# Attention recurrence: prediction matmul moved onto the PE-transposed key, with a new state layout, reordered PE/ACT/DVE steps and a fully unrolled step loop

A Trainium2 kernel in raw Bass, reviewed for correctness before it was run.

## The reference

~~~python
import numpy as np
import jax
import jax.numpy as jnp
def _softmax(x, axis=-1):
    return jax.nn.softmax(x, axis=axis)
def _gelu(x):
    return jax.nn.gelu(x, approximate=True)
def _silu(x):
    return jax.nn.silu(x)
def _sigmoid(x):
    return jax.nn.sigmoid(x)
def _layernorm(x, axis=-1, eps=1e-05):
    m = jnp.mean(x, axis=axis, keepdims=True)
    v = jnp.var(x, axis=axis, keepdims=True)
    return (x - m) / jnp.sqrt(v + eps)
def _scatter_add(tgt, idx, src, axis=0):
    return tgt.at[idx].add(src)
def _segment_sum(src, seg, n):
    return jax.ops.segment_sum(src, seg, n)
kernel_name = 'mk_sandwich_d1_jaxref_r2_46a774'
def setup_inputs(seed: int=0):
    np.random.seed(seed)
    _w = jnp.asarray
    def _L0_attn_setup():
        import jax, jax.numpy as jnp
        import numpy as np
        from jax import lax
        B, T, D, H = (4, 2048, 512, 16)
        d = D // H
        key = jax.random.key(seed)
        k0, k1, k2, k3, k4 = jax.random.split(key, 5)
        s = 1.0 / np.sqrt(D)
        x = jax.random.normal(k0, (B, T, D), dtype=jnp.float32)
        Wv = jax.random.normal(k1, (D, D), dtype=jnp.float32) * s
        Wo = jax.random.normal(k2, (D, D), dtype=jnp.float32) * s
        Wg = jax.random.normal(k3, (H, D), dtype=jnp.float32) * s
        Wb = jax.random.normal(k4, (H, D), dtype=jnp.float32) * s
        return {'x': x, 'Wv': Wv, 'Wo': Wo, 'Wg': Wg, 'Wb': Wb}
    _L0_attn_in = _L0_attn_setup()
    def _L0_ffn_setup():
        import jax, jax.numpy as jnp
        import numpy as np
        LN_EPS = 0.001
        EPS = 1e-05
        QB = 128.0
        def ste_round(x):
            return x + jax.lax.stop_gradient(jnp.round(x) - x)
        key = jax.random.key(seed)
        k1, k2 = jax.random.split(key)
        x = jax.random.normal(k1, (4, 4096, 512), dtype=jnp.float32)
        weight = jax.random.normal(k2, (512, 512), dtype=jnp.float32) * 0.02
        ln_gamma = jnp.ones((512,), dtype=jnp.float32)
        ln_beta = jnp.zeros((512,), dtype=jnp.float32)
        return {'x': x, 'weight': weight, 'ln_gamma': ln_gamma, 'ln_beta': ln_beta}
    _L0_ffn_in = _L0_ffn_setup()
    _d = {'L0_attn_x': _L0_attn_in['x'], 'L0_attn_Wv': _L0_attn_in['Wv'], 'L0_attn_Wo': _L0_attn_in['Wo'], 'L0_attn_Wg': _L0_attn_in['Wg'], 'L0_attn_Wb': _L0_attn_in['Wb'], 'L0_ffn_weight': _L0_ffn_in['weight'], 'L0_ffn_ln_gamma': _L0_ffn_in['ln_gamma'], 'L0_ffn_ln_beta': _L0_ffn_in['ln_beta']}
    _x0 = _d['L0_attn_x']
    _d['L0_attn_x'] = jax.random.normal(jax.random.fold_in(jax.random.key(seed), 1), (4, 4096, 512), dtype=_x0.dtype)
    del _x0
    return _d
def reference(L0_attn_x, L0_attn_Wv, L0_attn_Wo, L0_attn_Wg, L0_attn_Wb, L0_ffn_weight, L0_ffn_ln_gamma, L0_ffn_ln_beta):
    def _L0_attn_ref(x, Wv, Wo, Wg, Wb):
        import jax, jax.numpy as jnp
        import numpy as np
        from jax import lax
        B, T, D, H = (4, 2048, 512, 16)
        d = D // H
        Bb, Tt, Dd = x.shape
        dd = Dd // H
        rk = x.reshape(Bb, Tt, H, dd)
        rk = rk / jnp.maximum(jnp.linalg.norm(rk, axis=-1, keepdims=True), 1e-12)
        wk = jnp.pad(rk[:, :-1], ((0, 0), (1, 0), (0, 0), (0, 0)))
        v = (x @ Wv.T).reshape(Bb, Tt, H, dd)
        gate = jax.nn.sigmoid(x @ Wg.T)
        beta = jax.nn.sigmoid(x @ Wb.T)
        def step(S, inp):
            rk_t, wk_t, v_t, g_t, b_t = inp
            pred = jnp.einsum('bhk,bhkd->bhd', wk_t, S)
            err = (v_t - pred) * b_t[..., None]
            S = S + wk_t[..., None] * err[..., None, :]
            o = jnp.einsum('bhk,bhkd->bhd', rk_t, S) * g_t[..., None]
            return (S, o)
        to_time = lambda a: jnp.moveaxis(a, 1, 0)
        xs = (to_time(rk), to_time(wk), to_time(v), to_time(gate), to_time(beta))
        S0 = jnp.zeros((Bb, H, dd, dd), x.dtype)
        _, out = lax.scan(step, S0, xs)
        out = jnp.moveaxis(out, 0, 1).reshape(Bb, Tt, Dd)
        return out @ Wo.T
    def _L0_ffn_ref(x, weight, ln_gamma, ln_beta):
        import jax, jax.numpy as jnp
        import numpy as np
        LN_EPS = 0.001
        EPS = 1e-05
        QB = 128.0
        def ste_round(x):
            return x + jax.lax.stop_gradient(jnp.round(x) - x)
        mu = jnp.mean(x, axis=-1, keepdims=True)
        var = jnp.var(x, axis=-1, keepdims=True)
        xn = (x - mu) * jax.lax.rsqrt(var + LN_EPS) * ln_gamma + ln_beta
        beta = jnp.mean(jnp.abs(weight))
        w_q = jnp.clip(ste_round(weight / (beta + EPS)), -1.0, 1.0)
        gamma = jnp.max(jnp.abs(xn))
        xq = jnp.clip(xn * QB / gamma, -QB + EPS, QB - EPS)
        y = jnp.einsum('bsd,du->bsu', xq, w_q)
        return y * (gamma * beta / QB)
    x = L0_attn_x
    x = x + _layernorm(_L0_attn_ref(_layernorm(x, axis=-1), L0_attn_Wv, L0_attn_Wo, L0_attn_Wg, L0_attn_Wb), axis=-1)
    x = x + _layernorm(_L0_ffn_ref(_layernorm(x, axis=-1), L0_ffn_weight, L0_ffn_ln_gamma, L0_ffn_ln_beta), axis=-1)
    return x
_drawn_inputs = setup_inputs
def setup_inputs(seed=0):
    import zlib
    import numpy as np
    out = dict(_drawn_inputs(seed))
    spreads = {'L0_ffn_ln_gamma': (1.0, 0.2), 'L0_ffn_ln_beta': (0.0, 0.1)}
    factors = {}
    for name, (base, spread) in spreads.items():
        noise = np.random.default_rng([zlib.crc32(name.encode()), seed]).standard_normal(out[name].shape)
        drawn = base * np.exp(spread * noise) if base else spread * noise
        out[name] = jnp.asarray(drawn.astype(out[name].dtype))
    for name, factor in factors.items():
        out[name] = (out[name] * factor).astype(out[name].dtype)
    return out
~~~

## The kernel before

This version passed the check below.

Parts that the change does not touch are left out, as marked.

~~~python
from contextlib import ExitStack
import concourse.bass as bass
from concourse import mybir
ALU = mybir.AluOpType
ACT = mybir.ActivationFunctionType
AX_X = mybir.AxisListType.X
F32 = mybir.dt.float32
F16 = mybir.dt.float16
I32 = mybir.dt.int32
RMAX = bass.bass_isa.ReduceOp.max
RADD = bass.bass_isa.ReduceOp.add
P = 128
B, T, D, H = 4, 4096, 512, 16
HD = D // H
C = P // B
KB = D // P
HB = P // HD
NT = T // C
BODY = 8
HALF = C // 2
LN_EPS = 1e-5
FFN_LN_EPS = 1e-3
QB, Q_EPS = 128.0, 1e-5
NORM2_MIN = 1e-24
LN_SHIFT = 40
G = 4
NG = NT // G
PARTS3 = ((0, 0), (0, 1), (1, 0))
def setup(nc, io, k):
    with ExitStack() as ctx:
        def sb(name, shape, dt=F32):
            return ctx.enter_context(nc.sbuf_tensor(name, shape, dt))
        def sem(name):
            return ctx.enter_context(nc.semaphore(name))
# ... lines 35 to 51 left out
        banks = [ctx.enter_context(nc.psum_tensor(f"sbank{i}", [P, D], F32)) for i in range(2)]
# ... lines 53 to 98 left out
        def _(pe):
# ... lines 100 to 111 left out
            for kb in range(KB):
                last = pe.transpose(banks[0][:, 2 * H * kb:2 * H * kb + 2 * H],
                                    raw_g[:, P * kb:P * kb + P], k["ident"][0:2 * H, 0:2 * H])
            last.then_inc(turned, 1)
            pe.wait_ge(loaded["rows"], 32)
            pe.transpose(banks[1][:, 0:2 * KB], gb_rows[:, :], k["ident"][0:2 * KB, 0:2 * KB]).then_inc(turned, 1)
        @block.scalar
        def _(act):
            act.wait_ge(scale_s, 4)
            for n, (name, kb) in enumerate(turns):
                act.wait_ge(turned, n + 1)
                c = names.index(name)
                nc.scalar.activation(wt[name][:, kb, :], banks[n % 2][:, :], ACT.Identity,
                                     scale=down[:, c:c + 1]).then_inc(scaled, 1)
            act.wait_ge(turned, len(turns) + 1)
            nc.scalar.activation(wt_g[:, :, :].rearrange("p k n -> p (k n)"), banks[0][:, 0:KB * 2 * H], ACT.Identity,
                                 scale=down[:, 2:3]).then_inc(scaled, 1)
            act.wait_ge(turned, len(turns) + 2)
            nc.scalar.activation(k["gb_cols"][:, :], banks[1][:, 0:2 * KB], ACT.Copy).then_inc(rows_s, 1)
            act.wait_ge(rows_s, 1)
        @block.vector
        def _(dve):
            for c, n in enumerate(("v", "o")):
                dve.wait_ge(loaded[n], 16)
                dve.tensor_reduce(top[:, c:c + 1], raw[n][:, :, :].rearrange("p k n -> p (k n)"), AX_X, ALU.max,
                                  apply_absolute_value=True).then_inc(top_s, 1)
            dve.memset(top[:, 2:3], 0.0).then_inc(pad_s, 1)
            dve.wait_ge(pad_s, 1)
            dve.wait_ge(loaded["g"], 32)
            dve.tensor_reduce(top[0:2 * H, 2:3], raw_g[:, :], AX_X, ALU.max, apply_absolute_value=True).then_inc(top_s, 2)
            dve.wait_ge(loaded["f"], 16)
            dve.tensor_reduce(top[:, 3:4], raw["f"][:, :, :].rearrange("p k n -> p (k n)"), AX_X, ALU.add,
                              apply_absolute_value=True).then_inc(top_s, 1)
            dve.wait_ge(all_s, 2)
            dve.tensor_scalar(top_floor[:, :], top_all[:, :], 1e-30, None, ALU.max).then_inc(scale_s, 1)
            dve.wait_ge(scale_s, 1)
            dve.tensor_scalar(pow2[:, :].bitcast(I32), top_floor[:, :].bitcast(I32), 0x7F800000, None,
                              ALU.bitwise_and).then_inc(scale_s, 1)
            dve.wait_ge(scale_s, 2)
            dve.tensor_scalar(unit[:, :], pow2[:, :], 2.0, None, ALU.mult).then_inc(scale_s, 1)
            dve.wait_ge(scale_s, 3)
            dve.reciprocal(down[:, :], unit[:, :]).then_inc(scale_s, 1)
# ... lines 154 to 158 left out
            dve.tensor_scalar(k["gate_unit"][:, :], unit[:, 2:3], -1.0, None, ALU.mult)
            dve.tensor_scalar(k["w_mean"][:, :], top_all[:, 3:4], 1.0 / (D * D), None, ALU.mult).then_inc(thr_s, 1)
            dve.wait_ge(thr_s, 1)
            dve.tensor_scalar(thr[:, 0:1], k["w_mean"][:, :], Q_EPS, 0.5, ALU.add, ALU.mult).then_inc(thr_s, 1)
            dve.tensor_scalar(thr[:, 1:2], k["w_mean"][:, :], Q_EPS, -0.5, ALU.add, ALU.mult).then_inc(thr_s, 1)
            dve.wait_ge(thr_s, 3)
            dve.tensor_scalar(above[:, :, :], raw["f"][:, :, :], thr[:, 0:1], None, ALU.is_gt).then_inc(cmp_s, 1)
            dve.tensor_scalar(below[:, :, :], raw["f"][:, :, :], thr[:, 1:2], None, ALU.is_lt).then_inc(cmp_s, 1)
            dve.wait_ge(cmp_s, 2)
            dve.tensor_tensor(k["wq"][:, :, :], above[:, :, :], below[:, :, :], ALU.subtract).then_inc(wq_s, 1)
            dve.wait_ge(scaled, len(turns) + 1)
            dve.tensor_reduce(wo_sum[:, :], wt["o"][:, :, :], AX_X, ALU.add).then_inc(wo_summed, 1)
            dve.wait_ge(wo_summed, 1)
            dve.tensor_scalar(wo_mean[:, :], wo_sum[:, :], -1.0 / D, None, ALU.mult).then_inc(wo_meaned, 1)
            dve.wait_ge(wo_meaned, 1)
            for kb in range(KB):
# ... lines 175 to 185 left out
LAG_LOAD = 12
LAG_STATS = 11
LAG_VAR = 10
LAG_XHAT = 9
LAG_TURN = 9
LAG_NORM = 8
LAG_V = 7
LAG_GRAM = 6
LAG_OUT = -1
LAG_Y = -2
LAG_RES = -3
LAG_STATS2 = -4
LAG_Z = -5
LAG_MAX = -6
FIRST, LAST = -LAG_LOAD, NT - 1 - LAG_MAX
def attention(nc, io, k):
    with ExitStack() as ctx:
        def sb(name, shape, dt=F32):
            return ctx.enter_context(nc.sbuf_tensor(name, shape, dt))
        def bank(name):
            return ctx.enter_context(nc.psum_tensor(name, [P, D], F32))
        def sem(name):
            return ctx.enter_context(nc.semaphore(name))
# ... lines 209 to 221 left out
        rn0 = sb("rn0", [P, 2, H])
        rn_t = sb("rn_t", [P, 2, H])
        rn = sb("rn", [P, 2, H])
        val = sb("val", [P, 8, D])
        g_exp = sb("g_exp", [P, 2, 2 * H])
        g_den = sb("g_den", [P, 2 * H])
        gates = sb("gates", [P, 8, 2 * H])
        gate = sb("gate", [P, 8, H])
        key = sb("key", [P, 2, D])
        key_t = sb("key_t", [P, 8, H, C])
        kt = sb("kt", [P, 2, KB, P])
        kbd = sb("kbd", [P, 2, HB, KB, P])
        key_b = sb("key_b", [P, 8, D])
        b_mask = sb("b_mask", [P, C, H])
        gram = sb("gram", [P, C, H])
        m_t = sb("m_t", [P, C, 2, H])
        sys = sb("sys", [P, 2, C, C])
        t_t = sb("t_t", [P, 2, C, 2, H])
        rhs = sb("rhs", [P, 2, D])
        err = sb("err", [P, 2, D])
# ... lines 242 to 258 left out
        MULT = 2 * P
        x_loaded = [sem(f"x_loaded{i}") for i in range(4)]
        res_loaded = [sem(f"res_loaded{i}") for i in range(4)]
        x1_stored = [sem(f"x1_stored{i}") for i in range(4)]
        kbd_loaded = [sem(f"kbd_loaded{i}") for i in range(2)]
        gate_done = [sem(f"gate_done{i}") for i in range(8)]
        elim_mult = [sem(f"elim_mult{i}") for i in range(2)]
        elim_prod = [sem(f"elim_prod{i}") for i in range(2)]
        elim_done = [sem(f"elim_done{i}") for i in range(2)]
        names = """first_gate ln_sums ln_mean ln_var ln_veps ln_rstd ln_scale xhat_done sq_done xt_psum xt_hi xt_lo
            ss_sum ss_done ln_done rn0_done rn_sq rn_half rn_done v_psum g_psum v_done gexp_done gden_done gates_done gate_moved
            key_done keyt_done kt_psum kt_done kbd_zero keyb_done bmask_done gram_psum gram_done mt_done
            sys_done diag_done tt_done
            pred_psum rhs_done err_psum err_done s_psum state_done
            pred_done o_done ot_psum ot_hi ot_lo y_psum
            y_var y_veps y_rstd x1_done
            z_mean z_var z_gain z_veps z_rstd z_scale z_done z_kept
            max_done min_done""".split()
        s = {n: sem(n) for n in names}
        def spread(a):
            return a.unsqueeze(2).to_broadcast([P, H, HD])
        def heads(a):
            return a.rearrange("p (h e) -> p h e", h=H)
        def on(base, step, lag):
# ... lines 283 to 286 left out
        def times(base, many, more):
            return more if base is None else base * many + more
        def wait(eng, semaphore, count):
            if not isinstance(count, int) or count > 0:
                eng.wait_ge(semaphore, count)
        def quads(base, step, lag):
            return times(base, BODY // 4, (step + lag) // 4)
        def halves(base, step, lag):
            return times(base, BODY // 2, (step + lag) // 2)
        def eights(base, step, lag):
            return times(base, BODY // 8, (step + lag) // 8)
        def run(eng, step):
            turns = (NT - LAG_LOAD) // BODY
            for j in range(FIRST, BODY):
                step(None, j)
            with eng.Fori(1, turns) as base:
                for i in range(BODY):
                    step(base, i)
            for j in range(turns * BODY, LAST + 1):
                step(None, j)
        def later(l, part):
            def at(ring):
                return xt[:, ring % 4, part, :, :].rearrange("p k (b t) -> p k b t", b=B)
            return (at(l + 3)[:, :, :, C - 1:C], at(l)[:, :, :, 0:C - 1],
                    ps_xt[:, :].rearrange("p (k b t) -> p k b t", k=KB, b=B))
        block = ctx.enter_context(nc.Block())
        def rows(t, base, step, lag):
            return t[:, bass.ds(times(base, BODY * C, (step + lag) * C), C), :]
# ... lines 315 to 317 left out
        def _(sp):
            def step(base, j):
                n, l, live = on(base, j, LAG_LOAD)
                if live:
                    wait(sp, s["xhat_done"], n - 3)
                    wait(sp, s["sq_done"], n - 3)
                    wait(sp, s["ln_sums"], n - 3)
                    sp.dma_start(tile(x_in, l % 4), rows(io["x"], base, j, LAG_LOAD)).then_inc(x_loaded[l % 4], 16)
                n, l, live = on(base, j, LAG_GRAM)
                if live:
# ... lines 328 to 331 left out
                        sp.wait_ge(s["first_gate"], 1)
                    sp.dma_start(gate[0:P:C, l, :], gates[C - 1:P:C, (l - 1) % 8, H:2 * H]).then_inc(gate_done[l], 16)
                n, l, live = on(base, j, LAG_V)
                if live:
                    if isinstance(n, int) and n == 0:
                        sp.wait_ge(s["kbd_zero"], 1)
                    wait(sp, s["kt_done"], n + 1)
                    for i in range(HB):
                        sp.dma_start(kbd[HD * i:HD * i + HD, l % 2, i, :, :],
                                     kt[HD * i:HD * i + HD, l % 2, :, :]).then_inc(kbd_loaded[l % 2], 16)
                n, l, live = on(base, j, 0)
                if live:
                    wait(sp, s["x1_done"], n - 3)
                    sp.dma_start(tile(x_res, l % 4), rows(io["x"], base, j, 0)).then_inc(res_loaded[l % 4], 16)
                n, l, live = on(base, j, LAG_STATS2)
                if live:
                    wait(sp, s["x1_done"], n + 1)
                    sp.dma_start(k["x1_dram"][bass.ds(n, 1), :, :].rearrange("a p d -> (a p) d"),
                                 x1[:, l % 4, :]).then_inc(x1_stored[l % 4], 16)
            run(sp, step)
            for i in range(4):
                sp.wait_ge(x1_stored[i], 16 * NT // 4)
        @block.gpsimd
        def _(pool):
            pool.memset(state[:, 0, :], 0.0).then_inc(s["state_done"], 1)
            pool.memset(kbd[:, :, :, :, :], 0.0).then_inc(s["kbd_zero"], 1)
            pool.memset(gates[:, BODY - 1, :], 0.0).then_inc(s["first_gate"], 1)
            def step(base, j):
                n, l, live = on(base, j, LAG_XHAT)
# ... lines 361 to 375 left out
                n, l, live = on(base, j, LAG_STATS)
                if live:
                    wait(pool, s["ln_sums"], n + 1)
                    wait(pool, s["ln_var"], n - 3)
                    pool.tensor_tensor(ln_mean[:, l % 4, :], ln_sum[:, l % 2:l % 2 + 1].to_broadcast([P, 2]), k["mean_scales"][:, :],
                                       ALU.mult).then_inc(s["ln_mean"], 1)
                n, l, live = on(base, j, LAG_V)
                if live:
                    wait(pool, s["rn_done"], n + 1)
                    wait(pool, s["keyt_done"], n - 1)
                    wait(pool, s["kt_psum"], n - 1)
                    wait(pool, s["keyb_done"], n - 1)
                    pool.tensor_tensor(heads(key[:, l % 2, :]), heads(x_hat[:, l % 4, :]), spread(rn[:, l % 2, :]),
                                       ALU.mult).then_inc(s["key_done"], 1)
                n, l, live = on(base, j, LAG_GRAM)
                if live:
                    wait(pool, s["gates_done"], n + 1)
                    wait(pool, s["mt_done"], n)
                    wait(pool, s["s_psum"], n - 7)
                    beta = gates[:, l, 0:H]
                    pool.tensor_tensor(b_mask[:, :, :], beta.unsqueeze(1).to_broadcast([P, C, H]),
                                       k["neg_mask"][:, :].unsqueeze(2).to_broadcast([P, C, H]), ALU.mult).then_inc(s["bmask_done"], 1)
                    pool.tensor_tensor(heads(key_b[:, l, :]), heads(key[:, l % 2, :]), spread(beta),
                                       ALU.mult).then_inc(s["keyb_done"], 1)
                n, l, live = on(base, j, LAG_RES)
                if live:
# ... lines 402 to 422 left out
                if live:
                    wait(pool, s["gram_done"], n + 1)
                    wait(pool, s["bmask_done"], n + 1)
                    wait(pool, s["sys_done"], times(base, BODY // 2, (j + LAG_GRAM) // 2))
                    pool.tensor_tensor(m_t[:, :, l % 2, :], gram[:, :, :], b_mask[:, :, :], ALU.mult).then_inc(s["mt_done"], 1)
                n, l, live = on(base, j, 0)
                if live:
                    wait(pool, s["pred_done"], n + 1)
                    wait(pool, s["ot_psum"], n - 1)
                    wait(pool, gate_done[l], eights(base, j, 0) * 16 + 16)
                    pool.tensor_tensor(heads(o_g[:, l % 2, :]), heads(pred[:, :]), spread(gate[:, l, :]),
                                       ALU.mult).then_inc(s["o_done"], 1)
            run(pool, step)
        @block.scalar
        def _(act):
            def step(base, j):
                n, l, live = on(base, j, LAG_STATS)
                if live:
                    act.wait_ge(x_loaded[l % 4], quads(base, j, LAG_STATS) * 16 + 16)
                    wait(act, s["ln_sums"], n)
                    wait(act, s["ln_mean"], n - 1)
                    nc.scalar.activation(unread["ln", "sum"][:, :], x_in[:, l % 4, :], ACT.Copy,
# ... lines 445 to 467 left out
                if live:
                    wait(act, s["ln_scale"], n + 1)
                    act.wait_ge(x_loaded[l % 4], quads(base, j, LAG_XHAT) * 16 + 16)
                    wait(act, s["xt_psum"], n - 3)
                    wait(act, s["key_done"], n - 3)
                    sc = ln_sc[:, l % 2, :]
                    nc.scalar.activation(x_hat[:, l % 4, :], x_in[:, l % 4, :], ACT.Identity,
                                         scale=sc[:, 0:1], bias=sc[:, 1:2]).then_inc(s["xhat_done"], 1)
                    wait(act, s["ss_sum"], n - 1)
                    nc.scalar.activation(x_sq[:, l % 2, :], x_in[:, l % 4, :], ACT.Square,
                                         scale=sc[:, 0:1], bias=sc[:, 1:2]).then_inc(s["sq_done"], 1)
                n, l, live = on(base, j, LAG_NORM)
                if live:
                    wait(act, s["ss_done"], n + 1)
                    wait(act, s["rn0_done"], n)
                    nc.scalar.activation(ss_ln[:, :], ss[:, l % 2, :], ACT.Ln, scale=float(2 ** LN_SHIFT)).then_inc(s["ln_done"], 1)
                    wait(act, s["ln_done"], n + 1)
                    wait(act, s["rn_done"], n - 1)
# ... lines 486 to 488 left out
                if live:
# ... lines 490 to 494 left out
                    nc.scalar.activation(z[:, l % 2, :], x1[:, l % 4, :], ACT.Identity,
                                         scale=sc[:, 0:1], bias=sc[:, 1:2]).then_inc(s["z_done"], 1)
                n, l, live = on(base, j, LAG_GRAM)
                if live:
                    wait(act, s["gram_psum"], n + 1)
                    wait(act, s["mt_done"], n)
                    nc.scalar.activation(gram[:, :, :].rearrange("p i h -> p (i h)"), ps_gram[:, :], ACT.Copy).then_inc(s["gram_done"], 1)
                n, l, live = on(base, j, LAG_V)
                if live:
                    wait(act, s["v_psum"], n + 1)
                    wait(act, s["o_done"], n - 7)
                    wait(act, s["rhs_done"], n - 7)
                    nc.scalar.activation(val[:, l, :], ps_v[:, :], ACT.Copy).then_inc(s["v_done"], 1)
                n, l, live = on(base, j, 0)
                if live:
                    wait(act, s["err_psum"], n + 1)
                    wait(act, s["s_psum"], n - 1)
                    nc.scalar.activation(err[:, l % 2, :], ps_chain[:, :], ACT.Copy).then_inc(s["err_done"], 1)
                n, l, live = on(base, j, LAG_OUT)
                if live:
                    wait(act, s["ot_psum"], n + 1)
                    wait(act, s["y_psum"], n - 1)
                    nc.scalar.activation(ot[:, l % 2, 0, :, :].rearrange("p k t -> p (k t)"), ps_ot[:, :],
                                         ACT.Copy).then_inc(s["ot_hi"], 1)
                n, l, live = on(base, j, LAG_TURN)
                if live:
                    wait(act, s["xt_psum"], n + 1)
                    wait(act, s["g_psum"], n - 3)
                    last, most, src = later(l, 0)
                    nc.scalar.activation(last, src[:, :, :, 0:1], ACT.Copy)
                    nc.scalar.activation(most, src[:, :, :, 1:C], ACT.Copy).then_inc(s["xt_hi"], 1)
                n, l, live = on(base, j, LAG_V)
                if live:
                    wait(act, s["g_psum"], n + 1)
                    wait(act, s["gden_done"], n - 1)
                    nc.scalar.activation(g_exp[:, l % 2, :], ps_g[:, 0:2 * H], ACT.Exp,
                                         scale=k["gate_unit"][:, 0:1]).then_inc(s["gexp_done"], 1)
                n, l, live = on(base, j, 0)
                if live:
                    wait(act, s["s_psum"], n + 1)
                    wait(act, s["pred_psum"], n)
                    nc.scalar.activation(state[:, (l + 1) % 2, :], ps_s[:, :], ACT.Copy).then_inc(s["state_done"], 1)
                n, l, live = on(base, j, LAG_V)
                if live:
                    wait(act, s["kt_psum"], n + 1)
                    wait(act, s["gram_psum"], n - 1)
                    nc.scalar.activation(kt[:, l % 2, :, :].rearrange("p k t -> p (k t)"), ps_v[:, :],
                                         ACT.Copy).then_inc(s["kt_done"], 1)
            nc.scalar.preload_act_table_set("natural_log_exp_and_others")
            run(act, step)
        @block.vector
        def _(dve):
            def pair(base, j, ahead):
                q = j // 2 + ahead
                return times(base, BODY // 2, q), base is not None or 0 <= q < NT // 2, q % 2, times(base, BODY // 4, q // 2)
            def systems(base, j):
                q, live, r, _ = pair(base, j, 2)
                if live and j % 2 == 0:
                    wait(dve, s["mt_done"], q * 2 + 2)
                    wait(dve, s["tt_done"], q - 1)
                    dve.transpose(sys[:, r, :, :], m_t[:, :, :, :].rearrange("p i a h -> p i (a h)")).then_inc(s["sys_done"], 1)
# ... lines 556 to 565 left out
            def multipliers(base, j):
                lo, hi = columns(j)
                for (q, live, r, before), lo, hi in ((pair(base, j, 1), lo + HALF - 1, hi + HALF - 1), (pair(base, j, 2), lo, hi)):
# ... lines 569 to 574 left out
                    dve.tensor_copy(factors(r, lo, lo, hi), sys[:, r, lo + 1:C, lo:hi]).then_inc(elim_mult[r], 1)
            def solve(base, j, part):
                lo, hi = columns(j)
                mine = range(lo + (hi - lo) * part // 3, lo + (hi - lo) * (part + 1) // 3)
# ... lines 579 to 608 left out
            def step(base, j):
                n, l, live = on(base, j, 0)
                if live:
                    wait(dve, s["pred_psum"], n + 1)
                    wait(dve, s["v_done"], n + 1)
                    wait(dve, s["err_psum"], n - 1)
                    dve.tensor_tensor(rhs[:, l % 2, :], val[:, l, :], ps_chain[:, :], ALU.subtract).then_inc(s["rhs_done"], 1)
                systems(base, j)
                diagonal(base, j)
# ... lines 618 to 626 left out
                if k_live:
                    wait(dve, s["sq_done"], m + 1)
                    wait(dve, s["ss_done"], m)
                    dve.tensor_reduce(ss_raw[:, :], heads(x_sq[:, k_l % 2, :]), AX_X, ALU.add).then_inc(s["ss_sum"], 1)
                if live:
                    wait(dve, s["rn_sq"], n + 1)
# ... lines 633 to 635 left out
                if k_live:
                    wait(dve, s["ss_sum"], m + 1)
                    wait(dve, s["ln_done"], m - 1)
                    wait(dve, s["rn_half"], m - 1)
                    dve.tensor_scalar(ss[:, k_l % 2, :], ss_raw[:, :], NORM2_MIN, None, ALU.max).then_inc(s["ss_done"], 1)
                if live:
                    wait(dve, s["rn_half"], n + 1)
                    wait(dve, s["key_done"], n - 1)
                    dve.scalar_tensor_tensor(out=rn[:, l % 2, :], in0=t[:, 1, :], scalar=1.5, in1=y,
                                             op0=ALU.add, op1=ALU.mult).then_inc(s["rn_done"], 1)
# ... lines 646 to 670 left out
                if live:
                    wait(dve, s["err_done"], n + 1)
                    wait(dve, s["o_done"], n)
                    dve.tensor_tensor(pred[:, :], val[:, l, :], ps_chain[:, :], ALU.subtract).then_inc(s["pred_done"], 1)
                n, l, live = on(base, j, LAG_TURN)
                if live:
                    wait(dve, s["xt_hi"], n + 1)
                    wait(dve, s["g_psum"], n - 3)
                    (last_hi, most_hi, src), (last, most, _) = later(l, 0), later(l, 1)
                    dve.tensor_tensor(last, src[:, :, :, 0:1], last_hi, ALU.subtract)
                    dve.tensor_tensor(most, src[:, :, :, 1:C], most_hi, ALU.subtract).then_inc(s["xt_lo"], 1)
                n, l, live = on(base, j, LAG_V)
                if live:
                    wait(dve, s["key_done"], n + 1)
                    wait(dve, s["pred_psum"], n - 7)
                    wait(dve, s["gram_psum"], n - 7)
                    dve.transpose(key_t[:, l, :, :], heads(key[:, l % 2, :])).then_inc(s["keyt_done"], 1)
                n, l, live = on(base, j, LAG_V)
                if live:
                    wait(dve, s["gexp_done"], n + 1)
                    wait(dve, s["gates_done"], n)
                    dve.tensor_scalar(g_den[:, :], g_exp[:, l % 2, :], 1.0, None, ALU.add).then_inc(s["gden_done"], 1)
                if live:
                    wait(dve, s["gden_done"], n + 1)
                    wait(dve, gate_done[(l + 1) % 8], eights(base, j, LAG_V + 1) * 16)
                    wait(dve, s["keyb_done"], n - 7)
                    wait(dve, s["o_done"], n - 7)
                    dve.reciprocal(gates[:, l, :], g_den[:, :]).then_inc(s["gates_done"], 1)
                solve(base, j, 2)
                solved(base, j)
            run(dve, step)
        @block.tensor
        def _(pe):
            def blocks():
                for h in range(H):
                    for b in range(B):
                        yield h, slice(C * b, C * b + C), slice(HD * h, HD * h + HD)
            def chain_ready(base, j):
                n, l, live = on(base, j, 0)
                if live:
                    wait(pe, s["pred_done"], n)
                    wait(pe, s["state_done"], n + 1)
                    wait(pe, s["keyt_done"], n + 1)
            def error_ready(base, j):
                n, l, live = on(base, j, 0)
                if live:
                    wait(pe, s["tt_done"], times(base, BODY // 2, j // 2 + 1))
                    wait(pe, s["rhs_done"], n + 1)
            def gram_ready(base, j):
                n, l, live = on(base, j, LAG_GRAM)
                if live:
                    wait(pe, s["xt_lo"], upto(times(base, BODY, j + LAG_TURN)))
                    wait(pe, kbd_loaded[l % 2], halves(base, j, LAG_GRAM) * (16 * HB) + 16 * HB)
            def update_ready(base, j):
                n, l, live = on(base, j, 0)
                if live:
                    wait(pe, s["keyb_done"], n + 1)
                    wait(pe, s["err_done"], n + 1)
            def project(out, lhs, weights, steps):
                for i in steps:
                    kb, (a, w) = i // 3, PARTS3[i % 3]
                    last = pe.matmul(out, lhs[:, a, kb, :], weights[:, w, kb, :], start=(i == 0), stop=(i == 3 * KB - 1))
                return last
            WHOLE = 3 * KB
            PART = WHOLE // 2
            def step(base, j):
                n, l, live = on(base, j, 0)
                if live:
                    if not on(base, j - 1, LAG_Y)[2]:
                        chain_ready(base, j)
                    for h, q, e in blocks():
                        last = pe.matmul(ps_chain[q, e], key_t[q, l, h, :], state[q, l % 2, e], start=True, stop=True)
                    last.then_inc(s["pred_psum"], 1)
                v, v_l, v_live = on(base, j, LAG_V)
                if v_live:
                    wait(pe, s["kt_done"], v)
                    wait(pe, s["xt_lo"], upto(v + 2))
                    project(ps_v[:, :], xt[:, v_l % 4], k["wv"], range(PART - 1))
                gram_ready(base, j)
                if v_live:
                    project(ps_v[:, :], xt[:, v_l % 4], k["wv"], range(PART - 1, PART))
                n, l, live = on(base, j, LAG_GRAM)
                if live:
                    for g in range(KB):
                        for b in range(B):
                            q = slice(C * b, C * b + C)
                            out = ps_gram[q, :].rearrange("p (i h) -> p h i", h=H)[:, HB * g:HB * g + HB, :]
                            last = pe.matmul(out, kt[:, l % 2, g, q], kbd[:, l % 2, :, g, q], start=True, stop=True)
                    last.then_inc(s["gram_psum"], 1)
                if v_live:
                    project(ps_v[:, :], xt[:, v_l % 4], k["wv"], range(PART, WHOLE - 1))
                error_ready(base, j)
                if v_live:
                    project(ps_v[:, :], xt[:, v_l % 4], k["wv"], range(WHOLE - 1, WHOLE)).then_inc(s["v_psum"], 1)
                n, l, live = on(base, j, 0)
                if live:
                    for h, q, e in blocks():
                        last = pe.matmul(ps_chain[q, e], t_t[q, l // 2 % 2, :, l % 2, h], rhs[q, l % 2, e], start=True, stop=True)
                    last.then_inc(s["err_psum"], 1)
                n, l, live = on(base, j, LAG_OUT)
                if live:
                    wait(pe, s["ot_lo"], n)
                    wait(pe, s["o_done"], n + 1)
                    for kb in range(KB):
                        last = pe.transpose(ps_ot[:, P * kb:P * kb + P], o_g[:, l % 2, P * kb:P * kb + P], k["ident"][:, :])
                    last.then_inc(s["ot_psum"], 1)
                n, l, live = on(base, j, LAG_TURN)
                if live:
                    wait(pe, s["gram_done"], upto(times(base, BODY, j + LAG_GRAM + 1)))
                    if not on(base, j, LAG_GRAM)[2]:
                        wait(pe, s["xt_lo"], n)
                    wait(pe, s["xhat_done"], n + 1)
                    for kb in range(KB):
                        last = pe.transpose(ps_xt[:, P * kb:P * kb + P], x_hat[:, l % 4, P * kb:P * kb + P], k["ident"][:, :])
                    last.then_inc(s["xt_psum"], 1)
                if v_live:
                    wait(pe, s["v_done"], v + 1)
                    project(ps_g[:, 0:2 * H], xt[:, v_l % 4], k["wgb"], range(WHOLE)).then_inc(s["g_psum"], 1)
                y, y_l, y_live = on(base, j, LAG_Y)
                if y_live:
                    wait(pe, s["x1_done"], y)
                    wait(pe, s["ot_lo"], y + 1)
                    project(ps_y[:, :], ot[:, y_l % 2], k["wo"], range(PART - 1))
                update_ready(base, j)
                if y_live:
                    project(ps_y[:, :], ot[:, y_l % 2], k["wo"], range(PART - 1, PART))
                n, l, live = on(base, j, 0)
                if live:
                    for h, q, e in blocks():
                        last = pe.matmul(ps_s[q, e], key_b[q, l, e], err[q, l % 2, e],
                                         start=(isinstance(n, int) and n == 0 and h == 0), stop=True, skip_group_check=True)
                    last.then_inc(s["s_psum"], 1)
                if v_live:
                    wait(pe, s["key_done"], v + 1)
                    wait(pe, s["gexp_done"], v + 1)
                    for kb in range(KB):
                        last = pe.transpose(ps_v[:, P * kb:P * kb + P], key[:, v_l % 2, P * kb:P * kb + P], k["ident"][:, :])
                    last.then_inc(s["kt_psum"], 1)
                if y_live:
                    project(ps_y[:, :], ot[:, y_l % 2], k["wo"], range(PART, WHOLE - 1))
                    chain_ready(base, j + 1)
                    project(ps_y[:, :], ot[:, y_l % 2], k["wo"], range(WHOLE - 1, WHOLE)).then_inc(s["y_psum"], 1)
            run(pe, step)
FLAG_LOAD = 5
FLAG_Z = 3
FLAG_T = 2
FLAG_CLIP = 1
FBODY = 8
def feed_forward(nc, io, k):
    with ExitStack() as ctx:
        def sb(name, shape, dt=F32):
            return ctx.enter_context(nc.sbuf_tensor(name, shape, dt))
        def sem(name):
            return ctx.enter_context(nc.semaphore(name))
# ... lines 825 to 848 left out
        ps_z = [ctx.enter_context(nc.psum_tensor(f"ps_z{i}", [P, G * P], F32)) for i in range(KB)]
        ps_f = [ctx.enter_context(nc.psum_tensor(f"ps_f{i}", [P, D], F32)) for i in range(G)]
# ... lines 851 to 854 left out
        s = {n: sem(n) for n in names}
        def run(eng, step):
            for j in range(-FLAG_LOAD, FBODY):
                step(None, j)
# ... lines 859 to 863 left out
        def on(base, step, lag):
            g = step + lag if base is None else base * FBODY + (step + lag)
            return g, (step + lag) % FBODY, not isinstance(g, int) or 0 <= g < NG
        def wait(eng, semaphore, count):
            if not isinstance(count, int) or count > 0:
                eng.wait_ge(semaphore, count)
        block = ctx.enter_context(nc.Block())
        @block.sync
# ... lines 872 to 918 left out
        def _(act):
            act.wait_ge(s["f_gb"], 1)
            def inputs(base, j, blocks):
                g, r, live = on(base, j, FLAG_T)
                for kb in blocks if live else ():
                    act.wait_ge(s["f_zt"], g * KB + (kb + 1))
                    if kb == 0:
                        wait(act, s["f_clip"], g)
                    nc.scalar.activation(u[:, kb, :], ps_z[kb][:, :], ACT.Identity, scale=gb[:, kb:kb + 1],
                                         bias=gb[:, KB + kb:KB + kb + 1]).then_inc(s["f_u"], 1)
            def outputs(base, j, lag, q):
                g, r, live = on(base, j, lag)
# ... lines 931 to 1049 left out
def build(nc, x, Wv, Wo, Wg, Wb, Wf, gamma, beta, out):
    io = dict(x=x, Wv=Wv, Wo=Wo, Wg=Wg, Wb=Wb, Wf=Wf, gamma=gamma, beta=beta, out=out)
    with ExitStack() as ctx:
        def sb(name, shape, dt=F32):
            return ctx.enter_context(nc.sbuf_tensor(name, shape, dt))
        k = dict(
# ... lines 1056 to 1064 left out
            x1_dram=nc.dram_tensor("x1_scratch", (NT, P, D), F32).ap(),
# ... lines 1066 to 1069 left out
_INS = ["L0_attn_x", "L0_attn_Wv", "L0_attn_Wo", "L0_attn_Wg", "L0_attn_Wb", "L0_ffn_weight", "L0_ffn_ln_gamma", "L0_ffn_ln_beta"]
def kernel(**inputs):
# ... lines 1072 to 1077 left out
    for name in _INS:
        a = _np.ascontiguousarray(inputs[name])
        arrays[f"in_{name}"] = a
        args.append(nc.dram_tensor(f"in_{name}", a.shape, _mybir.dt.from_np(a.dtype), kind="ExternalInput").ap())
    out = nc.dram_tensor("out_0", (B, T, D), F32, kind="ExternalOutput").ap()
# ... lines 1083 to 1086 left out
~~~

## The change

The VectorE transpose of the key (`key_t`) is dropped. The prediction matmul now takes the PE-transposed copy `kt`, which already exists for the Gram matrix and grows to an eight-slot ring. The state is laid out with the head within its group on the partition quadrant and (group, batch) on the columns, and `turned_blocks` walks row and column tiles diagonally. The key transpose, gate projection, state copy and last elimination part are reordered, and the dynamic loop becomes a plain Python loop over all steps.

~~~diff
--- before.py
+++ after.py
@@ -227,10 +227,9 @@
         g_den = sb("g_den", [P, 2 * H])
         gates = sb("gates", [P, 8, 2 * H])
         gate = sb("gate", [P, 8, H])
         key = sb("key", [P, 2, D])
-        key_t = sb("key_t", [P, 8, H, C])
-        kt = sb("kt", [P, 2, KB, P])
+        kt = sb("kt", [P, 8, KB, P])
         kbd = sb("kbd", [P, 2, HB, KB, P])
         key_b = sb("key_b", [P, 8, D])
         b_mask = sb("b_mask", [P, C, H])
         gram = sb("gram", [P, C, H])
@@ -266,9 +265,9 @@
         elim_prod = [sem(f"elim_prod{i}") for i in range(2)]
         elim_done = [sem(f"elim_done{i}") for i in range(2)]
         names = """first_gate ln_sums ln_mean ln_var ln_veps ln_rstd ln_scale xhat_done sq_done xt_psum xt_hi xt_lo
             ss_sum ss_done ln_done rn0_done rn_sq rn_half rn_done v_psum g_psum v_done gexp_done gden_done gates_done gate_moved
-            key_done keyt_done kt_psum kt_done kbd_zero keyb_done bmask_done gram_psum gram_done mt_done
+            key_done kt_psum kt_done kbd_zero keyb_done bmask_done gram_psum gram_done mt_done
             sys_done diag_done tt_done
             pred_psum rhs_done err_psum err_done s_psum state_done
             pred_done o_done ot_psum ot_hi ot_lo y_psum
             y_var y_veps y_rstd x1_done
@@ -294,16 +293,10 @@
         def halves(base, step, lag):
             return times(base, BODY // 2, (step + lag) // 2)
         def eights(base, step, lag):
             return times(base, BODY // 8, (step + lag) // 8)
-        def run(eng, step):
-            turns = (NT - LAG_LOAD) // BODY
-            for j in range(FIRST, BODY):
-                step(None, j)
-            with eng.Fori(1, turns) as base:
-                for i in range(BODY):
-                    step(base, i)
-            for j in range(turns * BODY, LAST + 1):
+        def run(step):
+            for j in range(FIRST, LAST + 1):
                 step(None, j)
         def later(l, part):
             def at(ring):
                 return xt[:, ring % 4, part, :, :].rearrange("p k (b t) -> p k b t", b=B)
@@ -337,9 +330,9 @@
                         sp.wait_ge(s["kbd_zero"], 1)
                     wait(sp, s["kt_done"], n + 1)
                     for i in range(HB):
                         sp.dma_start(kbd[HD * i:HD * i + HD, l % 2, i, :, :],
-                                     kt[HD * i:HD * i + HD, l % 2, :, :]).then_inc(kbd_loaded[l % 2], 16)
+                                     kt[HD * i:HD * i + HD, l, :, :]).then_inc(kbd_loaded[l % 2], 16)
                 n, l, live = on(base, j, 0)
                 if live:
                     wait(sp, s["x1_done"], n - 3)
                     sp.dma_start(tile(x_res, l % 4), rows(io["x"], base, j, 0)).then_inc(res_loaded[l % 4], 16)
@@ -347,9 +340,9 @@
                 if live:
                     wait(sp, s["x1_done"], n + 1)
                     sp.dma_start(k["x1_dram"][bass.ds(n, 1), :, :].rearrange("a p d -> (a p) d"),
                                  x1[:, l % 4, :]).then_inc(x1_stored[l % 4], 16)
-            run(sp, step)
+            run(step)
             for i in range(4):
                 sp.wait_ge(x1_stored[i], 16 * NT // 4)
         @block.gpsimd
         def _(pool):
@@ -381,9 +374,8 @@
                                        ALU.mult).then_inc(s["ln_mean"], 1)
                 n, l, live = on(base, j, LAG_V)
                 if live:
                     wait(pool, s["rn_done"], n + 1)
-                    wait(pool, s["keyt_done"], n - 1)
                     wait(pool, s["kt_psum"], n - 1)
                     wait(pool, s["keyb_done"], n - 1)
                     pool.tensor_tensor(heads(key[:, l % 2, :]), heads(x_hat[:, l % 4, :]), spread(rn[:, l % 2, :]),
                                        ALU.mult).then_inc(s["key_done"], 1)
@@ -431,9 +423,9 @@
                     wait(pool, s["ot_psum"], n - 1)
                     wait(pool, gate_done[l], eights(base, j, 0) * 16 + 16)
                     pool.tensor_tensor(heads(o_g[:, l % 2, :]), heads(pred[:, :]), spread(gate[:, l, :]),
                                        ALU.mult).then_inc(s["o_done"], 1)
-            run(pool, step)
+            run(step)
         @block.scalar
         def _(act):
             def step(base, j):
                 n, l, live = on(base, j, LAG_STATS)
@@ -524,25 +516,26 @@
                     nc.scalar.activation(last, src[:, :, :, 0:1], ACT.Copy)
                     nc.scalar.activation(most, src[:, :, :, 1:C], ACT.Copy).then_inc(s["xt_hi"], 1)
                 n, l, live = on(base, j, LAG_V)
                 if live:
+                    wait(act, s["kt_psum"], n + 1)
+                    wait(act, s["gram_psum"], n - 7)
+                    wait(act, s["pred_psum"], n - 7)
+                    nc.scalar.activation(kt[:, l, :, :].rearrange("p k t -> p (k t)"), ps_v[:, :],
+                                         ACT.Copy).then_inc(s["kt_done"], 1)
+                n, l, live = on(base, j, 0)
+                if live:
+                    wait(act, s["s_psum"], n + 1)
+                    wait(act, s["pred_psum"], n)
+                    nc.scalar.activation(state[:, (l + 1) % 2, :], ps_s[:, :], ACT.Copy).then_inc(s["state_done"], 1)
+                n, l, live = on(base, j, LAG_V)
+                if live:
                     wait(act, s["g_psum"], n + 1)
                     wait(act, s["gden_done"], n - 1)
                     nc.scalar.activation(g_exp[:, l % 2, :], ps_g[:, 0:2 * H], ACT.Exp,
                                          scale=k["gate_unit"][:, 0:1]).then_inc(s["gexp_done"], 1)
-                n, l, live = on(base, j, 0)
-                if live:
-                    wait(act, s["s_psum"], n + 1)
-                    wait(act, s["pred_psum"], n)
-                    nc.scalar.activation(state[:, (l + 1) % 2, :], ps_s[:, :], ACT.Copy).then_inc(s["state_done"], 1)
-                n, l, live = on(base, j, LAG_V)
-                if live:
-                    wait(act, s["kt_psum"], n + 1)
-                    wait(act, s["gram_psum"], n - 1)
-                    nc.scalar.activation(kt[:, l % 2, :, :].rearrange("p k t -> p (k t)"), ps_v[:, :],
-                                         ACT.Copy).then_inc(s["kt_done"], 1)
             nc.scalar.preload_act_table_set("natural_log_exp_and_others")
-            run(act, step)
+            run(step)
         @block.vector
         def _(dve):
             def pair(base, j, ahead):
                 q = j // 2 + ahead
@@ -678,14 +671,9 @@
                     wait(dve, s["g_psum"], n - 3)
                     (last_hi, most_hi, src), (last, most, _) = later(l, 0), later(l, 1)
                     dve.tensor_tensor(last, src[:, :, :, 0:1], last_hi, ALU.subtract)
                     dve.tensor_tensor(most, src[:, :, :, 1:C], most_hi, ALU.subtract).then_inc(s["xt_lo"], 1)
-                n, l, live = on(base, j, LAG_V)
-                if live:
-                    wait(dve, s["key_done"], n + 1)
-                    wait(dve, s["pred_psum"], n - 7)
-                    wait(dve, s["gram_psum"], n - 7)
-                    dve.transpose(key_t[:, l, :, :], heads(key[:, l % 2, :])).then_inc(s["keyt_done"], 1)
+                solve(base, j, 2)
                 n, l, live = on(base, j, LAG_V)
                 if live:
                     wait(dve, s["gexp_done"], n + 1)
                     wait(dve, s["gates_done"], n)
@@ -695,23 +683,29 @@
                     wait(dve, gate_done[(l + 1) % 8], eights(base, j, LAG_V + 1) * 16)
                     wait(dve, s["keyb_done"], n - 7)
                     wait(dve, s["o_done"], n - 7)
                     dve.reciprocal(gates[:, l, :], g_den[:, :]).then_inc(s["gates_done"], 1)
-                solve(base, j, 2)
                 solved(base, j)
-            run(dve, step)
+            run(step)
         @block.tensor
         def _(pe):
             def blocks():
                 for h in range(H):
                     for b in range(B):
                         yield h, slice(C * b, C * b + C), slice(HD * h, HD * h + HD)
+            def turned_blocks():
+                for g in range(KB):
+                    for turn in range(HB):
+                        for i in range(HB):
+                            b, h = (i + turn) % B, HB * g + i
+                            yield (g, b, h, slice(HD * i, HD * i + HD), slice(C * b, C * b + C), slice(HD * h, HD * h + HD),
+                                   slice(HD * (B * g + b), HD * (B * g + b) + HD))
             def chain_ready(base, j):
                 n, l, live = on(base, j, 0)
                 if live:
                     wait(pe, s["pred_done"], n)
                     wait(pe, s["state_done"], n + 1)
-                    wait(pe, s["keyt_done"], n + 1)
+                    wait(pe, s["kt_done"], n + 1)
             def error_ready(base, j):
                 n, l, live = on(base, j, 0)
                 if live:
                     wait(pe, s["tt_done"], times(base, BODY // 2, j // 2 + 1))
@@ -737,14 +731,14 @@
                 n, l, live = on(base, j, 0)
                 if live:
                     if not on(base, j - 1, LAG_Y)[2]:
                         chain_ready(base, j)
-                    for h, q, e in blocks():
-                        last = pe.matmul(ps_chain[q, e], key_t[q, l, h, :], state[q, l % 2, e], start=True, stop=True)
+                    for g, b, h, r, q, e, f in turned_blocks():
+                        last = pe.matmul(ps_chain[q, e], kt[r, l, g, q], state[r, l % 2, f], start=True, stop=True)
                     last.then_inc(s["pred_psum"], 1)
                 v, v_l, v_live = on(base, j, LAG_V)
                 if v_live:
-                    wait(pe, s["kt_done"], v)
+                    wait(pe, s["gexp_done"], v)
                     wait(pe, s["xt_lo"], upto(v + 2))
                     project(ps_v[:, :], xt[:, v_l % 4], k["wv"], range(PART - 1))
                 gram_ready(base, j)
                 if v_live:
@@ -754,9 +748,9 @@
                     for g in range(KB):
                         for b in range(B):
                             q = slice(C * b, C * b + C)
                             out = ps_gram[q, :].rearrange("p (i h) -> p h i", h=H)[:, HB * g:HB * g + HB, :]
-                            last = pe.matmul(out, kt[:, l % 2, g, q], kbd[:, l % 2, :, g, q], start=True, stop=True)
+                            last = pe.matmul(out, kt[:, l, g, q], kbd[:, l % 2, :, g, q], start=True, stop=True)
                     last.then_inc(s["gram_psum"], 1)
                 if v_live:
                     project(ps_v[:, :], xt[:, v_l % 4], k["wv"], range(PART, WHOLE - 1))
                 error_ready(base, j)
@@ -783,10 +777,13 @@
                     for kb in range(KB):
                         last = pe.transpose(ps_xt[:, P * kb:P * kb + P], x_hat[:, l % 4, P * kb:P * kb + P], k["ident"][:, :])
                     last.then_inc(s["xt_psum"], 1)
                 if v_live:
+                    wait(pe, s["key_done"], v + 1)
                     wait(pe, s["v_done"], v + 1)
-                    project(ps_g[:, 0:2 * H], xt[:, v_l % 4], k["wgb"], range(WHOLE)).then_inc(s["g_psum"], 1)
+                    for kb in range(KB):
+                        last = pe.transpose(ps_v[:, P * kb:P * kb + P], key[:, v_l % 2, P * kb:P * kb + P], k["ident"][:, :])
+                    last.then_inc(s["kt_psum"], 1)
                 y, y_l, y_live = on(base, j, LAG_Y)
                 if y_live:
                     wait(pe, s["x1_done"], y)
                     wait(pe, s["ot_lo"], y + 1)
@@ -795,23 +792,20 @@
                 if y_live:
                     project(ps_y[:, :], ot[:, y_l % 2], k["wo"], range(PART - 1, PART))
                 n, l, live = on(base, j, 0)
                 if live:
-                    for h, q, e in blocks():
-                        last = pe.matmul(ps_s[q, e], key_b[q, l, e], err[q, l % 2, e],
-                                         start=(isinstance(n, int) and n == 0 and h == 0), stop=True, skip_group_check=True)
+                    for g, b, h, r, q, e, f in turned_blocks():
+                        last = pe.matmul(ps_s[r, f], key_b[q, l, e], err[q, l % 2, e],
+                                         start=(isinstance(n, int) and n == 0 and b == h), stop=True, skip_group_check=True)
                     last.then_inc(s["s_psum"], 1)
                 if v_live:
-                    wait(pe, s["key_done"], v + 1)
-                    wait(pe, s["gexp_done"], v + 1)
-                    for kb in range(KB):
-                        last = pe.transpose(ps_v[:, P * kb:P * kb + P], key[:, v_l % 2, P * kb:P * kb + P], k["ident"][:, :])
-                    last.then_inc(s["kt_psum"], 1)
+                    wait(pe, s["kt_done"], v + 1)
+                    project(ps_g[:, 0:2 * H], xt[:, v_l % 4], k["wgb"], range(WHOLE)).then_inc(s["g_psum"], 1)
                 if y_live:
                     project(ps_y[:, :], ot[:, y_l % 2], k["wo"], range(PART, WHOLE - 1))
                     chain_ready(base, j + 1)
                     project(ps_y[:, :], ot[:, y_l % 2], k["wo"], range(WHOLE - 1, WHOLE)).then_inc(s["y_psum"], 1)
-            run(pe, step)
+            run(step)
 FLAG_LOAD = 5
 FLAG_Z = 3
 FLAG_T = 2
 FLAG_CLIP = 1
~~~

## The check

The check is the build for the chip, then a run in the instruction-level simulator with its race detector on. The run must end, and the outputs must be finite and agree with the reference within bounds. The ways it can end:

A. it passes
B. a data race: two accesses to the same memory (SBUF, PSUM or DRAM) that nothing orders, a PSUM bank conflict among them
C. a semaphore race: a wait that different increments can meet, or an increment or clear that is not ordered with a wait and can change what the wait sees
D. deadlock or hang: instructions wait on each other for ever, whether the build finds the cycle, the simulator stops, or the run times out
E. NaN or inf turns up in an output or on the way
F. wrong values: finite, but they differ from the reference by more than the check allows
G. a read of memory that was never written or still holds another tile's data, or an access out of bounds
H. the build refuses the kernel: no space, an operand or instruction that the hardware rules do not allow, or a check of the builder such as low-precision accumulation
I. the chip stops the program with an error

## The review, before the run

**Layout.** `kt[r, l, g, q]` holds the 32 key dims of head 4g+i by the 32 times of batch b. `state[r, l % 2, f]` holds key dims by value dims with f = 32·(4g+b). The product lands in `ps_chain[q, e]` as time by value. The update `key_b[q, l, e]`ᵀ·`err[q, l % 2, e]` lands in `ps_s[r, f]`, the layout the prediction reads. KB·HB·HB = 64 blocks cover both banks completely, so nothing unwritten is read. Each matmul's two operands share a start partition.

**Start flag.** At n = 0, `b == h` holds only for g = 0, turn = 0: blocks (0,0), (1,1), (2,2), (3,3). Each is the first write in its quadrant of `ps_s`. Later blocks find clear bits and overwrite, and later steps accumulate.

**`kt` ring of 8.** At step j, ACT writes tile j+7 into the slot of tile j−1. It waits `gram_psum` n−7 and `pred_psum` n−7, which cover both PE readers of tile n−8. The kbd DMA that read that tile finished before its Gram, because `gram_ready` waits on `kbd_loaded`. `chain_ready` now waits `kt_done` n+1 directly.

**`kbd` ring of 2.** SP waits only for `kt_done` n+1, and the old `gram_psum` n−1 wait behind it is gone. In the same step, however, ACT's Gram copy waits `gram_psum` ≥ j+7 = n before the kt copy. So Gram n−2 is complete before its half is overwritten. The same order stops tile n+2's DMAs from meeting tile n's `kbd_loaded` wait.

**`key` ring of 2.** The remaining readers are the PE transpose and Pool's `key_b`. Pool waits `kt_psum` n−1 and `keyb_done` n−1. Pool's own key→`key_b` order used to pass through DVE's `key_done` wait before `gates_done`. It now passes through `gates_done` ← `gexp_done` ← `g_psum` ← PE's `key_done` wait. That still holds because the gate projection now follows the key transposes.

**`ps_v` and `ps_g`.** The rotation is now v, kt, g. The v projection waits `gexp_done` v, the transposes wait `v_done` v+1, and the gate projection waits `kt_done` v+1. This is safe even if the two names share a bank.

**`xt`.** The gate projection is later in the step but remains the last reader. ACT and DVE wait `g_psum` n−3, which covers tile n−4; that tile was projected two steps earlier.

**State.** The copy waits `s_psum` n+1 and `pred_psum` n. The next prediction waits `state_done` n+1, with the Pool memset as the first count. This is unchanged.

**Deadlock.** PE order is gram, v, err, ot, xt, kt, s, g. ACT consumes in exactly that order. The transposes need `key_done` j+8, which needs `rn_done` j+8 from DVE step j−1 and `kt_psum` j+6. DVE's `gexp_done` wait needs PE, ACT and Pool work of its own step, but no DVE work behind it. `tt_done` for pair j//2 comes from earlier steps. No cycle was found, including steps −7, 0–2 and the tail.

**Unrolling.** FIRST = −12 to LAST = 133 through the `base is None` path, which already ran for the prologue and tail. All five `run` calls changed. About 256 PE matmuls per step over 128 tiles is large but straightforward.

**Space and names.** `key_t` frees 16 KiB per partition and `kt` adds 12 KiB. All visible uses of `keyt_done` are gone. Loop variables in `turned_blocks` do not clobber `n`, `l`, `v`, `y` or `s`.

**Least trusted place.** Row tile and column tile used to be equal in the prediction and state matmuls. Now quadrant 1 of `ps_chain` is written by row tile 1 at position 1 and by row tile 0 at position 4. The Trainium skill's "PSUM — Partial Sum Buffer" page says writes from different row tiles into one bank and quadrant at the same time collide. `ps_s` has the same pattern. No address overlaps between these blocks within a step, and PE matmuls complete in program order. A race detector that orders PE with itself stays quiet; one that models row tiles would report a bank conflict.

A 70%, B 16%, C 2%, D 4%, E 1%, F 3%, G 1%, H 2%, I 1%

Forecast: A

## The result

The version failed with a data race.

~~~text
PsumBankConflict: PSUM bank conflict (core 0): PE WRITE(ps_chain) and the earlier PE WRITE(ps_chain) both use PSUM bank 5, partitions 32-63, and nothing orders them: the earlier instruction is PE instruction #367 and engine PE is only synchronized with PE instructions through #353. PSUM collision: two Tensor Engine matmuls from different row tiles (stationary operands at SBUF partitions 32 and 0, tiling mode 32x32) write the same PSUM bank quadrant (partitions 32-63 and 32-63) without ordering. The PE array runs different row tiles of one tiling mode concurrently; on trn2 this is NRT error 1004 (PSUM_COLLISION) at 4 or more fp32 columns per matmul and silently wrong sums at 1-2 columns. Order the two with a semaphore wait, or put them on different banks. (neuron-cc's scheduler fences such pairs, in a pass concourse does not run; Tile serializes the accesses to each PSUM bank.)
Prior Instruction I-31520 :  PE Matmult out=[dt.float32@ps_chain_set+16416:[[512, 32], [1, 32]]] in=[dt.float32@state_set+32800:[[1024, 32], [1, 32]], dt.float32@kt_set+131104:[[4096, 32], [1, 32]]] start_tensor_calc=True stop_tensor_calc=True tile_size=(32, 32) tile_position=(32, 32) 
Current Instruction I-31523 :  PE Matmult out=[dt.float32@ps_chain_set+16384:[[512, 32], [1, 32]]] in=[dt.float32@state_set+32:[[1024, 32], [1, 32]], dt.float32@kt_set+32:[[4096, 32], [1, 32]]] start_tensor_calc=True stop_tensor_calc=True tile_size=(32, 32) tile_position=(0, 32) 
~~~

## Why

**The fault.** The change replaces `blocks()` with `turned_blocks()` in two matmul sets. The prediction becomes `pe.matmul(ps_chain[q, e], kt[r, l, g, q], state[r, l % 2, f], start=True, stop=True)`. The operands start at partition 32·i, which sets the row tile. The output starts at partition 32·b, which sets the column tile and the PSUM quadrant.

With `b, h = (i + turn) % B, HB * g + i`, the first blocks for g = 0 run as (row tile, quadrant):

- turn 0: (0,0), (1,1), (2,2), (3,3)
- turn 1: (0,1), (1,2), (2,3), (3,0)

Within one turn each quadrant is written once. Across turns it is written by another row tile, and no wait stands between turns. Only the 64th block increments `pred_psum`.

**The message, decoded.** A row of `ps_chain` is 512 elements, of `state` 1024, of `kt` 4096.

- Prior: `ps_chain_set+16416` is 32·512 + 32, so quadrant 1, h = 1. `state_set+32800` is 32·1024 + 32, so row tile 1, f = 32. `kt_set+131104` is 32·4096 + 32. This is block (1,1) of turn 0, index 1.
- Current: `ps_chain_set+16384` is quadrant 1, h = 0. `state_set+32` and `kt_set+32` start at partition 0, so row tile 0. This is block (0,1) of turn 1, index 4.

The names I-31520 and I-31523 differ by three, as indices 1 and 4 do. The offsets also give l = 0 and state slot 0, so n is a multiple of 8. The columns are disjoint (32–63 and 0–31), but the rule goes by bank and quadrant. PE was synchronized only through #353, and the prior matmul is #367.

The old loop took operands and output from the same `q`, so row tile always equalled column tile. The error matmuls still do.

**A second site.** The update `pe.matmul(ps_s[r, f], key_b[q, l, e], err[q, l % 2, e], ...)` has row tile b and quadrant i. Quadrant 0 gets row tile 0 in turn 0 and row tile 1 in turn 1. By the same rule it conflicts; the run stopped before showing it.

**Repair (none shown; not run).** Make `turn` the outermost loop of `turned_blocks`, with `g` inside it. Each quadrant then keeps one row tile through a turn's 16 blocks, four of which write it, and three boundaries remain per set. At each boundary, let the turn's last matmul increment a semaphore and let PE wait for it. Use one semaphore per set, with target 3·n + turn for turn = 1, 2, 3 before that turn starts.

This would order the writes of different row tiles to one quadrant, not merely quiet the check. Inside a turn, different row tiles still write different quadrants of one bank, as the old loop's did. The start flag still works: `b == h` holds only for g = 0, turn 0, the first write in each quadrant of `ps_s`. Between sets, the existing waits on `rhs_done`, `pred_done` and `state_done` already order PE.

Separate banks are harder: four row tiles need four banks per set, and the attention code shown names eight PSUM tensors. Whether any of them share a bank is in declarations left out above.

The eight-slot `kt`, the ACT and DVE reordering, the moved gate projection and the unrolled `run` do not cause this report. The run does not settle whether they are correct past this point, nor what the added waits would cost.

## On a chip

Yes, harm is to be expected on trn2: the PSUM page of the Trainium skill records, as measured, that writes from different row tiles of one tiling mode into one bank and quadrant at the same time raise error 1004 at four or more fp32 columns, and these matmuls write 32. The tool message says the same. No chip run of this kernel is shown.

## The review in hindsight

The review named the cause and the very pair: "quadrant 1 of `ps_chain` is written by row tile 1 at position 1 and by row tile 0 at position 4". It also saw that `ps_s` has the same pattern. It still forecast A, giving B only 16%.

The step that went wrong is "No address overlaps between these blocks within a step, and PE matmuls complete in program order." Neither point answers the rule it had just cited. That rule goes by bank and quadrant, so disjoint columns do not help. Completion in order does not keep two row tiles from running at the same time, which the rule forbids on one bank and quadrant.

It then made the outcome depend on whether the race detector models row tiles. That was a guess about the tool, made although letter B names a PSUM bank conflict.

The code pointed the same way. The old `blocks()` kept operand and output on the same `q`, so the passing version was no evidence for mixed row tiles. The turned order separates quadrants only inside a group of four, and no `wait` stands between one group and the next.

## What to carry to other kernels

When a change lets row tile and column tile differ in small packed matmuls, list (row tile, bank, quadrant) for consecutive instructions and look for two row tiles on one bank and quadrant with no wait between them for the earlier one's completion. Disjoint columns and program order on TensorE do not make such a pair safe. A diagonal order keeps row tiles on different quadrants only inside one turn, so check the boundary between turns as well.
